# A change to a kernel

A Trainium2 kernel in raw Bass. Each change is traced through the code before it is run; then its result is given, and at the end why.

## The inputs

From the reference program:

~~~python
kernel_name = 'mk_gnn_preln_d1_gnn_r8_0f360e'
_drawn_inputs = setup_inputs
def setup_inputs(seed: int=0):
    np.random.seed(seed)
    _w = jnp.asarray
    def _rec_inputs():
        import jax
        import jax.numpy as jnp
        _gk = jax.random.key(seed)
        x = -0.0009044 + 1 * jax.random.normal(jax.random.fold_in(_gk, 1), (12500, 16), jnp.float32)
        src = jax.random.randint(jax.random.fold_in(_gk, 2), (400000,), 0, 12500, jnp.int32)
        dst = jnp.minimum((12500 * jax.random.uniform(jax.random.fold_in(_gk, 3), (400000,)) ** 2.0).astype(jnp.int32), 99999)
        _o = jnp.argsort(dst, stable=True)
        src = src[_o]
        dst = dst[_o]
        edge_attr_64 = -2.32664e-05 + 0.999985 * jax.random.normal(jax.random.fold_in(_gk, 12), (400000, 64), jnp.float32)
        edge_weight1 = jax.random.uniform(jax.random.fold_in(_gk, 13), (400000, 1), jnp.float32, 0.0, 1)
        return (x, src, dst, edge_attr_64, edge_weight1)
    x, src, dst, edge_attr_64, edge_weight1 = _rec_inputs()
    def _L0_gnn_setup():
        import jax, jax.numpy as jnp
        import numpy as np
        N_NODES = 12500
        N_EDGES = 800000
        H = 16
        RF_DIM = 64
        key = jax.random.key(seed)
        ks = jax.random.split(key, 7)
        feat = jax.random.normal(ks[0], (N_NODES, H), dtype=jnp.float32)
        review_feat = jax.random.normal(ks[1], (N_EDGES, RF_DIM), dtype=jnp.float32)
        edge_w = jax.random.uniform(ks[2], (N_EDGES, 1), dtype=jnp.float32)
        src_idx = jax.random.randint(ks[3], (N_EDGES,), 0, N_NODES, dtype=jnp.int32)
        dst_idx = jax.random.randint(ks[4], (N_EDGES,), 0, N_NODES, dtype=jnp.int32)
        b1 = float(np.sqrt(6.0 / (H + H)))
        W_node = jax.random.uniform(ks[5], (H, H), minval=-b1, maxval=b1, dtype=jnp.float32)
        b2 = float(np.sqrt(6.0 / (H + RF_DIM)))
        W_review = jax.random.uniform(ks[6], (H, RF_DIM), minval=-b2, maxval=b2, dtype=jnp.float32)
        return {'feat': feat, 'review_feat': review_feat, 'edge_w': edge_w, 'src_idx': src_idx, 'dst_idx': dst_idx, 'W_node': W_node, 'W_review': W_review}
    _L0_gnn_all = _L0_gnn_setup()
    _L0_gnn_in = {k: v for k, v in _L0_gnn_all.items() if k in ('W_node', 'W_review')}
    del _L0_gnn_all
    return {'x': x, 'src': src, 'dst': dst, 'edge_attr_64': edge_attr_64, 'edge_weight1': edge_weight1, 'L0_gnn_W_node': _L0_gnn_in['W_node'], 'L0_gnn_W_review': _L0_gnn_in['W_review']}
def setup_inputs(seed=0):
    import zlib
    import numpy as np
    out = dict(_drawn_inputs(seed))
    spreads = {}
    factors = {}
    for name, (base, spread) in spreads.items():
        noise = np.random.default_rng([zlib.crc32(name.encode()), seed]).standard_normal(out[name].shape)
        drawn = base * np.exp(spread * noise) if base else spread * noise
        out[name] = jnp.asarray(drawn.astype(out[name].dtype))
    for name, factor in factors.items():
        out[name] = (out[name] * factor).astype(out[name].dtype)
    return out
~~~

## The kernel

This version passes the check below. Parts that the changes do not touch are left out, as marked.

~~~python
from contextlib import ExitStack
import concourse.bass as bass
from concourse import mybir
ALU = mybir.AluOpType
ACT = mybir.ActivationFunctionType
AX = mybir.AxisListType
F32 = mybir.dt.float32
I32 = mybir.dt.int32
F16 = mybir.dt.float16
U8 = mybir.dt.uint8
P = 128
J = 5
GROUP = J * P
WINDOW = 64
EPS = 1e-5
# ... lines 16 to 23 stand in the diff
LOW = NA * P
STEPS = 16
RANKS = P // STEPS
WIDTH = (4, 6, 7, 7, 7, 8, 8, 8, 8, 8, 8, 8, 7, 7, 6, 5)
BACK = (12.0, 10.0, 12.0, 13.0, 12.0, 14.5, 15.0, 15.5, 16.25, 17.5, 17.0, 16.5, 15.0, 16.0, 14.0, 13.0)
WIDEST = 8
COPIES = [sum(w > WIDEST // 2 for w in WIDTH[:x]) for x in range(STEPS + 1)]
# ... lines 31 to 36 stand in the diff
START = [start_of(j) for j in range(P)]
BLOCKS = STEPS // 2
COLS = 2 * RANKS
HOT = COLS * LISTS + 4
# ... lines 41 to 58 stand in the diff
    src: bass.AP,
    dst: bass.AP,
    edge_attr: bass.AP,
# ... lines 62 to 65 left out
):
    N, H = x.shape
    E, R = edge_attr.shape
    F = R + H
    FS = R + 2 * H
    C = LISTS
    NP = N // C
    TILES = E // P
    NG = TILES // J
    NQ = GATHERED * GROUPS
    NSG = SORTED * GROUPS
# ... lines 77 to 83 stand in the diff
    BLOCK = 32
    QB = NPAD // (4 * BLOCK)
    ROUNDS = 7
    RB = QB // ROUNDS
    LAST = (N - 3 * QB * BLOCK) // BLOCK
    REST_ROWS = N - (3 * QB + LAST) * BLOCK
    assert QB == ROUNDS * RB and 0 < REST_ROWS and QB - RB < LAST < QB
    def by_blocks(dram, sbuf, low, high):
# ... lines 92 to 96 left out
        if high == QB:
            yield (dram[N - REST_ROWS:N, :], sbuf[3 * BLOCK:3 * BLOCK + REST_ROWS, LAST, :])
    with ExitStack() as ctx:
        def sb(name, shape, dt=F32):
            return ctx.enter_context(nc.sbuf_tensor(name, shape, dt))
        def sem(name):
            return ctx.enter_context(nc.semaphore(name))
        acc_raw = sb("acc", [P, N + WINDOW])
        acc = acc_raw[0:FS, :]
        base_row = acc_raw[FS:FS + 1, 0:NG].bitcast(I32)
        rel_t = sb("rel_t", [P, TILES])
# ... lines 108 to 115 stand in the diff
        low_all = sb("low_all", [P, 2, HOT], F16)
        big = sb("big", [P, 2 * NA * HOT // 2 + P * H])
        masked = sb("masked", [C, RANKS, FOLD, H])
        hot = big[:, 0:NA * HOT].bitcast(F16).rearrange("p (k a n) -> p k a n", k=2, a=NA)
        found_h = big[0:C, NA * HOT:NA * HOT + P * H].rearrange("p (j f) -> p j f", f=H)
# ... lines 121 to 126 left out
        beyond = big[0:C, NA * HOT:NA * HOT + SORTED * P].rearrange("p (u j) -> p u j", j=P)
        x_blocks = big[:, at:at + QB * H].rearrange("p (k f) -> p k f", f=H)
        out_sb = big[:, at + QB * H:at + 2 * QB * H].rearrange("p (k f) -> p k f", f=H)
# ... lines 130 to 137 stand in the diff
        mid = sb("mid", [P, RS * J * (FS + WINDOW + WINDOW // 2)])
        vals_s = mid[:, 0:RS * J * FS].rearrange("p (s j f) -> p s j f", s=RS, f=FS)
        sel_s = mid[:, RS * J * FS:RS * J * (FS + WINDOW)].rearrange("p (s j w) -> p s j w", s=RS, w=WINDOW)
        hit_s = mid[:, RS * J * (FS + WINDOW):].bitcast(F16).rearrange("p (s j w) -> p s j w", s=RS, w=WINDOW)
        x_sb = mid[0:C, 0:NP * H].rearrange("p (i f) -> p i f", f=H)
        xc = mid[0:C, NP * H:2 * NP * H].rearrange("p (i f) -> p i f", f=H)
        sq = mid[0:C, 2 * NP * H:3 * NP * H].rearrange("p (i f) -> p i f", f=H)
# ... lines 145 to 152 stand in the diff
        iota_i = sel_p[:, 0, 0:2, :].rearrange("p j w -> p (j w)").bitcast(I32)
        back_row = sel_p[:, 0, 2:4, :].rearrange("p j w -> p (j w)")
        start_row = sel_p[:, 3, 0:2, :].rearrange("p j w -> p (j w)")
        stat = sel_p[0:C, 1:3].rearrange("p s j w -> p (s j w)")[:, 0:4 * NP].rearrange("p (k i) -> p k i", k=4)
        iota = sb("iota", [P, P])
        edge_no = sb("edge_no", [P, P], F16)
        own_i = sb("own_i", [P, NA], I32)
        own = sb("own", [P, NA])
        digit = sb("digit", [P, WIDEST], F16)
        width_row = sb("width_row", [P, P])
        top_row = sb("top_row", [P, P])
        zeros = sb("zeros", [P, H])
        ones = sb("ones", [P, P])
        w_rows = sb("w_rows", [H, FS])
        w_cols = sb("w_cols", [FS, BLOCK])
        span = sb("span", [C, 3, J])
        reach = sb("reach", [1, 4])
        reach_i = sb("reach_i", [1, 1], I32)
        over = sb("over", [P, 2])
        turn = sb("turn", [P, 8])
# ... lines 173 to 176 left out
        found = [ctx.enter_context(nc.psum_tensor(f"found{i}", [P, 2 * BANK], F32)) for i in range(2)]
# ... lines 178 to 186 left out
        digits_made = sem("digits_made")
# ... lines 188 to 214 left out
        begun_sp, begun_pool, begun_act, begun_dve, begun_pe = [sem(f"begun_{e}") for e in ("sp", "pool", "act", "dve", "pe")]
# ... lines 216 to 230 left out
        perm_in = sem("perm_in")
        unsorted = sem("unsorted")
        h_placed = sem("h_placed")
        ea_s = [sem(f"ea_s{s}") for s in range(RS)]
        ea_p = [sem(f"ea_p{s}") for s in range(RP)]
        h_in = [sem(f"h_in{s}") for s in range(RP)]
        hit_s_in = sem("hit_s_in")
        hit_p_in = sem("hit_p_in")
        sel_s_in = sem("sel_s_in")
        sel_p_in = sem("sel_p_in")
        summed_s = sem("summed_s")
        summed_p = sem("summed_p")
        acc_step = sem("acc_step")
# ... lines 244 to 262 left out
        HALF_F = H // 2
        def groups_ahead(x):
            return SUMS[x + 2] if x + 2 < STEPS else SUMS[x + 2 - STEPS]
        def groups_unsorted(x):
            return SUMS[x + 1] if x + 1 < STEPS else []
        def seg_p(x):
            return seg[x % 2][0:F, 0:WINDOW]
        def seg_s(g):
            x = step_of(g)
            n = 1 + g - SUMS[x][0]
            return seg[x % 2][0:FS, n * WINDOW:(n + 1) * WINDOW]
        def edge_of(g):
# ... lines 275 to 280 stand in the diff
        @block.sync
        def _(sp):
# ... lines 283 to 285 left out
            sp.dma_start(src_place[:, GATHERED:, :], src_tiles[:, GATHERED:, :]).then_inc(src_in, 16)
            sp.dma_start(src_place[:, 0:GATHERED, :], src_tiles[:, 0:GATHERED, :]).then_inc(rest_in, 16)
# ... lines 288 to 293 left out
            for i in range(2):
                sp.dma_start(h_ext[i * NPAD + N:(i + 1) * NPAD, :], zeros[0:NPAD - N, :]).then_inc(h_second, 16)
            sp.dma_start(low_dram[:, SORTED * P * LISTS:], zeros[0:1, 0:2].bitcast(F16)).then_inc(low_stored, 16)
            sp.wait_ge(h_done, 1)
            sp.dma_start(h_ext[0:N, :].rearrange("(p i) f -> p i f", p=C), xc).then_inc(h_stored, 16)
            sp.dma_start(h_ext[NPAD:NPAD + N, :].rearrange("(p i) f -> p i f", p=C), xc).then_inc(h_second, 16)
# ... lines 300 to 302 left out
            def load_low(u, b, slot):
                nc.sync.dma_start(low_all[:, slot, :], low_dram[:, bass.ds(u * (P * LISTS) + b * (COLS * LISTS), HOT)].to_broadcast([P, HOT])
                             ).then_inc(low_in[slot], 16)
            def load_s(u, g):
                rows = edge_attr[bass.ds((u + GATHERED) * (LISTS * P) + g * GROUP, GROUP), :]
                sp.dma_start(vals_s[:, g % RS, :, 0:R], rows.rearrange("(j e) f -> e j f", j=J)).then_inc(ea_s[g % RS], 16)
            def load_p(q, slot):
                rows = edge_attr[bass.ds(q * GROUP, GROUP), :]
                sp.dma_start(vals_p[:, slot, :, 0:R], rows.rearrange("(j e) f -> e j f", j=J)).then_inc(ea_p[slot], 16)
            end = sp.alloc_register("end_sp")
            sp.reg_mov(end, 1 << 20)
            with sp.Fori(0, end) as ps:
                sp.wait_ge(pass_open, ps + 1)
                sp.sem_inc(begun_sp, 1)
                roll = sp.value_load(turn_i[0:1, 0:1], min_val=0, max_val=ROUNDS_SRC - 1)
                sp.dma_start(h_rows.rearrange("p (k f) -> p k f", f=H),
                             h_ext[bass.ds(roll * (SHIFT * P), NPAD), :].rearrange("(k p) f -> p k f", p=P)).then_inc(h_back, 16)
                for q in range(RP):
                    load_p(q, q)
                sp.wait_ge(digits_made, 2)
                for g in range(RS):
                    load_s(0, g)
                def low_ahead(u, x, next_u):
                    b = x // 2
                    sp.wait_ge(hot_in, ps * (SORTED * BLOCKS) + u * BLOCKS + b + 1)
                    sp.sem_inc(begun_sp, 1)
                    if b + 2 < BLOCKS:
                        load_low(u, b + 2, b % 2)
                    else:
                        load_low(next_u, b + 2 - BLOCKS, b % 2)
# ... lines 333 to 339 stand in the diff
                    if g + RS < GROUPS:
                        load_s(u, g + RS)
                    else:
                        load_s(u + 1, g + RS - GROUPS)
# ... lines 344 to 364 stand in the diff
                sp.wait_ge(reach_done, ps + 1)
                sp.sem_inc(begun_sp, 1)
                sp.reg_load(end, reach_i[0:1, 0:1])
            loops = passes_on(sp)
            ahead = sp.snap(loops * (SORTED * BLOCKS // 2 * 16) + 16)
            sp.wait_ge(low_in[0], ahead)
# ... lines 371 to 376 stand in the diff
                for dram, place in by_blocks(out, out_sb, low_round * RB, high_round * RB):
                    sp.dma_start(dram, place).then_inc(out_stored, 16)
# ... lines 379 to 381 left out
        def _(pool):
# ... lines 383 to 390 left out
            nc.gpsimd.iota(iota_i, pattern=[[1, P]], base=0, channel_multiplier=0).then_inc(rows_made, 1)
            nc.gpsimd.iota(own_i[:], pattern=[[P, NA]], base=0, channel_multiplier=1)
            for x in range(STEPS):
                nc.gpsimd.memset(width_row[:, x * RANKS:(x + 1) * RANKS], float(WIDTH[x]))
# ... lines 395 to 401 left out
            nc.gpsimd.memset(acc, 0.0).then_inc(acc_step, 1)
# ... lines 403 to 406 left out
            with pool.Fori(0, end) as ps:
                pool.wait_ge(pass_open, ps + 1)
                pool.wait_ge(h_back, ps * 16 + 16)
                pool.sem_inc(begun_pool, 1)
                nc.gpsimd.tensor_copy(table[:, 0].rearrange("p k f -> p (k f)"), h_rows).then_inc(top_done, 1)
                pool.wait_ge(top_done, ps + 1)
                pool.sem_inc(begun_pool, 1)
                nc.gpsimd.tensor_tensor(table[:, 1].rearrange("p k f -> p (k f)"), h_rows,
                                        table[:, 0].rearrange("p k f -> p (k f)"), ALU.subtract).then_inc(table_done, 1)
                for q in range(NQ):
                    if q >= RP:
                        pool.wait_ge(summed_p, ps * NQ + (q - RP + 1))
                        pool.sem_inc(begun_pool, 1)
                    for j in range(J):
# ... lines 421 to 423 left out
                        ).then_inc(h_in[q % RP], 16)
                pool.wait_ge(reach_done, ps + 1)
                pool.sem_inc(begun_pool, 1)
                pool.reg_load(end, reach_i[0:1, 0:1])
        @block.scalar
        def _(act):
            act.wait_ge(src_in, 16)
            nc.scalar.copy(src_f[:, GATHERED * P:], src_i[:, GATHERED * P:]).then_inc(src_float, 1)
# ... lines 432 to 434 left out
            nc.scalar.copy(src_f[:, 0:GATHERED * P], src_i[:, 0:GATHERED * P]).then_inc(src_float, 1)
# ... lines 436 to 446 left out
            nc.scalar.copy(w_cols[:, 0:H], turn_bank[FIRST_W % 4][0:FS, 0:H]).then_inc(placed, 1)
# ... lines 448 to 460 left out
            for b in range(2):
                nc.scalar.dma_start(low_all[:, b, :], low_dram[:, b * COLS * LISTS:b * COLS * LISTS + HOT].to_broadcast([P, HOT])
# ... lines 463 to 472 left out
            with act.Fori(0, end) as ps:
                def weigh(sel, hit, tile):
                    for j in range(J):
                        last = nc.scalar.activation(sel[:, j, :], hit[:, j, :], ACT.Copy, scale=wgt_t[:, bass.ds(tile + j, 1)])
# ... lines 477 to 483 stand in the diff
                def place_h(u, g):
                    act.wait_ge(unsorted, ps * NSG + u * GROUPS + SUMS[step_of(g)][-1] + 1)
                    nc.scalar.copy(vals_s[:, g % RS, :, R:FS],
                                   edge_of(g).rearrange("p (q f) -> p q f", f=2 * H)).then_inc(h_placed, 1)
                def round_ranks(u):
                    for i in range(2):
                        act.wait_ge(ranks_turned, ps * (2 * SORTED) + u * 2 + i + 1)
# ... lines 491 to 500 stand in the diff
                round_ranks(0)
                with act.Fori(0, SORTED - 1) as t:
# ... lines 503 to 517 stand in the diff
                act.wait_ge(reach_done, ps + 1)
                act.sem_inc(begun_act, 1)
                act.reg_load(end, reach_i[0:1, 0:1])
        @block.vector
        def _(dve):
# ... lines 523 to 527 left out
            dve.sem_inc(pass_open, 1)
            dve.wait_ge(x_in, 16)
            link(nc.vector.tensor_reduce(stat[:, 0, :], x_sb, AX.X, ALU.add))
            link(nc.vector.tensor_scalar(stat[:, 1, :], stat[:, 0, :], 1.0 / H, None, ALU.mult))
            link(nc.vector.tensor_tensor(xc, x_sb, stat[:, 1, :].unsqueeze(2).to_broadcast([C, NP, H]), ALU.subtract))
            link(nc.vector.tensor_tensor(sq, xc, xc, ALU.mult))
            link(nc.vector.tensor_reduce(stat[:, 0, :], sq, AX.X, ALU.add))
            nc.vector.tensor_scalar(stat[:, 1, :], stat[:, 0, :], 1.0 / H, EPS, ALU.mult, ALU.add).then_inc(var_done, 1)
# ... lines 536 to 543 left out
            nc.vector.scalar_tensor_tensor(out=xc, in0=xc, scalar=0.0,
                                           in1=stat[:, 3, :].unsqueeze(2).to_broadcast([C, NP, H]),
                                           op0=ALU.max, op1=ALU.mult).then_inc(h_done, 1)
# ... lines 547 to 564 left out
            nc.vector.tensor_scalar(w_rows[:, R:FS], w_rows[:, R:FS], 1.0 / SCALE, None, ALU.mult).then_inc(w_scaled, 1)
# ... lines 566 to 569 left out
            link(nc.vector.tensor_scalar(start_row, start_row, ROUNDER, None, ALU.add))
            link(nc.vector.tensor_scalar(start_row, start_row, ROUNDER, None, ALU.subtract))
            link(nc.vector.tensor_scalar(top_row[:], width_row[:], float(-NA), float(CHUNKS), ALU.mult, ALU.add))
            link(nc.vector.tensor_tensor(start_row, start_row, top_row[:], ALU.min))
            link(nc.vector.tensor_scalar(start_row, start_row, float(P), None, ALU.mult))
            dve.wait_ge(turned, FIRST_W)
            link(nc.vector.tensor_scalar(node, key_a, 1.0 / P, 0.5 / P - 0.5, ALU.mult, ALU.add))
            link(nc.vector.tensor_scalar(node, node, ROUNDER, None, ALU.add))
            link(nc.vector.tensor_scalar(node, node, ROUNDER, None, ALU.subtract))
            nc.vector.scalar_tensor_tensor(out=key_b, in0=node, scalar=float(-P), in1=key_a, op0=ALU.mult, op1=ALU.add).then_inc(pos_done, 1)
# ... lines 580 to 583 left out
            link(nc.vector.tensor_scalar(temp, node, 0.0, float(NPAD), ALU.is_lt, ALU.mult))
            link(nc.vector.tensor_tensor(node, node, temp, ALU.add))
            link(nc.vector.tensor_scalar(temp, node, 1.0 / LOW, 0.5 / LOW - 0.5, ALU.mult, ALU.add))
            link(nc.vector.tensor_scalar(temp, temp, ROUNDER, None, ALU.add))
# ... lines 588 to 596 stand in the diff
            by_group = dst_f.rearrange("c (s e) -> c s e", s=J)
            link(nc.vector.tensor_reduce(span[:, 0, :], by_group, AX.X, ALU.min))
            link(nc.vector.tensor_reduce(span[:, 2, :], by_group, AX.X, ALU.max))
            nc.vector.tensor_tensor(span[:, 1, :], span[:, 2, :], span[:, 0, :], ALU.subtract).then_inc(span_done, 1)
            nc.vector.tensor_tensor(by_group, by_group, span[:, 0, :].unsqueeze(2).to_broadcast([C, J, GROUP]),
# ... lines 602 to 604 left out
            dve.wait_ge(digits_made, 2)
            dve.wait_ge(placed, FIRST_REL)
            dve.wait_ge(low_in[0], 16)
            for a in range(NA):
                last = hot_column(0, a)
            last.then_inc(hot_in, 1)
# ... lines 611 to 613 left out
            link(nc.vector.tensor_scalar(reach[:, 1:2], reach[:, 0:1], 1.0 / WINDOW, 0.5 / WINDOW - 0.5, ALU.mult, ALU.add))
# ... lines 615 to 620 left out
            with dve.Fori(0, end) as ps:
# ... lines 622 to 631 left out
                def mark(u):
                    nc.vector.tensor_tensor(mask[:], digit_now[:, bass.ds(u, 1), :].rearrange("p o j -> p (o j)").unsqueeze(1).to_broadcast([C, WIDEST, P]),
                                            digit[0:C, :].unsqueeze(2).to_broadcast([C, WIDEST, P]), ALU.is_equal).then_inc(mask_in, 1)
# ... lines 635 to 638 left out
                def mask_low(u, x):
                    before = ps * (SORTED * STEPS) + u * STEPS + x
                    dve.wait_ge(found_in, before + 1)
                    if x == 0:
                        dve.wait_ge(mask_in, ps * SORTED + u + 1)
                    dve.wait_ge(chosen, before)
                    nc.vector.tensor_tensor(masked[:], rows_of(x, 0, FOLD), masks_of(x, 0, FOLD), ALU.mult).then_inc(masked_low, 1)
                def copy_high(u, x):
# ... lines 647 to 649 left out
                    dve.sem_inc(begun_dve, 1)
                    nc.vector.copy_predicated(masked[:, :, 0:WIDTH[x] - FOLD, :], masks_of(x, FOLD, WIDTH[x]), rows_of(x, FOLD, WIDTH[x])).then_inc(masked_in, 1)
                def fold_four(u, x):
# ... lines 653 to 656 left out
                    nc.vector.tensor_tensor(masked[:, :, 0:2, :], masked[:, :, 0:2, :], masked[:, :, 2:4, :], ALU.add).then_inc(folded, 1)
                def fold_two(u, x):
                    dve.wait_ge(folded, ps * (SORTED * STEPS) + u * STEPS + (x + 1))
                    nc.vector.tensor_tensor(found_h[:, x * RANKS:(x + 1) * RANKS, :], masked[:, :, 0, :], masked[:, :, 1, :], ALU.add).then_inc(chosen, 1)
                def find_hits(hit, tile):
# ... lines 662 to 668 stand in the diff
                    pairs = pos_t[:, bass.ds(u, 1), g * J:(g + 1) * J, :].rearrange("p o q i -> p (o q) i")
                    nc.vector.tensor_tensor(perm[:, g % RS].rearrange("p q (e i) -> p q e i", i=2),
                                            edge_no[:].rearrange("p (e i) -> p e i", i=2).unsqueeze(1).to_broadcast([P, J, P // 2, 2]),
                                            pairs.unsqueeze(2).to_broadcast([P, J, P // 2, 2]),
                                            ALU.is_equal).then_inc(perm_in, 1)
                def add_p(q, x, before):
                    base = dve.value_load(base_row[0:1, bass.ds(q, 1)], min_val=0, max_val=N)
                    dve.wait_ge(summed_p, ps * NQ + q + 1)
                    dve.wait_ge(acc_step, before)
                    window = acc[0:F, bass.ds(base, WINDOW)]
                    nc.vector.scalar_tensor_tensor(out=window, in0=seg_p(x),
                                                   scalar=count_p[0:F, 0:1], in1=window, op0=ALU.mult, op1=ALU.add).then_inc(acc_step, 1)
                def add_s(u, g, before):
                    base = dve.value_load(base_row[0:1, bass.ds(u * GROUPS + (NQ + g), 1)], min_val=0, max_val=N)
                    dve.wait_ge(summed_s, ps * NSG + u * GROUPS + SUMS[step_of(g)][-1] + 1)
                    dve.wait_ge(acc_step, before)
                    window = acc[:, bass.ds(base, WINDOW)]
                    nc.vector.scalar_tensor_tensor(out=window, in0=seg_s(g),
                                                   scalar=count_s[0:FS, 0:1], in1=window, op0=ALU.mult, op1=ALU.add).then_inc(acc_step, 1)
                def split_ranks(u):
                    for i in range(2):
                        dve.wait_ge(ranks_turned, ps * (2 * SORTED) + u * 2 + i + 1)
                        dve.wait_ge(rank_top, ps * (2 * SORTED) + u * 2 + i + 1)
                        fs = slice(i * HALF_F, (i + 1) * HALF_F)
                        nc.vector.tensor_tensor(by_rank[:, 1, fs, :],
# ... lines 694 to 701 stand in the diff
                        mask_low(0, step - 1)
                        copy_high(0, step - 1)
# ... lines 704 to 732 stand in the diff
                    mark(u)
                    for step in range(STEPS):
# ... lines 735 to 742 left out
                            fold_two(u, step - 1)
                        for g in groups_unsorted((step + 1) % STEPS):
# ... lines 745 to 751 stand in the diff
                            hits_s(t if step + 2 < STEPS else t + 1, g)
                    mask_low(u, STEPS - 1)
                    copy_high(u, STEPS - 1)
                    fold_four(u, STEPS - 1)
                    fold_two(u, STEPS - 1)
                    add_of_p(STEPS - 1)
# ... lines 758 to 764 stand in the diff
                    nxt[0] += 1
                    ins.then_inc(next_step, 1)
                    dve.wait_ge(next_step, ps * NEXT + nxt[0])
                    dve.sem_inc(begun_dve, 1)
# ... lines 769 to 774 stand in the diff
                                                ).then_inc(next_step, 1)
                    if step == 1:
                        dve.wait_ge(next_step, ps * NEXT + 1)
                        nc.vector.tensor_reduce(over[0:C, 0:1], beyond.rearrange("p u j -> p (u j)"), AX.X, ALU.max).then_inc(over_found, 1)
                    if step == 4:
                        dve.wait_ge(over_all, ps + 1)
                        after(nc.vector.tensor_scalar(turn[:, 1:2], found[0][:, 0:1], 1.0, float(ROUNDS_SRC - 1), ALU.min, ALU.mult))
                        after(nc.vector.tensor_scalar(turn[:, 1:2], turn[:, 1:2], 1.0, None, ALU.add))
                        after(nc.vector.tensor_tensor(reach[:, 2:3], reach[:, 1:2], turn[0:1, 1:2], ALU.mult))
                        nc.vector.tensor_copy(reach_i[:], reach[:, 2:3]).then_inc(reach_done, 1)
                    if step == 5:
                        after(nc.vector.tensor_scalar(turn[:, 0:1], turn[:, 0:1], 1.0, None, ALU.add))
                        after(nc.vector.tensor_tensor(turn[:, 2:3], turn[:, 0:1], turn[:, 1:2], ALU.is_lt))
                        after(nc.vector.tensor_tensor(turn[:, 0:1], turn[:, 0:1], turn[:, 2:3], ALU.mult))
                        after(nc.vector.tensor_scalar(turn[:, 3:4], turn[:, 2:3], float(-WINDOW), float(WINDOW), ALU.mult, ALU.add))
# ... lines 790 to 797 stand in the diff
                    if step == 8:
                        after(nc.vector.tensor_tensor(beyond, digit_now[:], top_row[0:C, :].unsqueeze(1).to_broadcast([C, SORTED, P]), ALU.is_lt))
                    if step == 9:
                        after(nc.vector.scalar_tensor_tensor(out=digit_now[:], in0=beyond, scalar=100.0, in1=digit_now[:], op0=ALU.mult, op1=ALU.add))
                    if step:
# ... lines 803 to 814 stand in the diff
                    if step == STEPS - 2:
                        dve.wait_ge(hit_s_in, ps * NSG + NSG)
                        dve.wait_ge(hit_p_in, ps * NQ + NQ)
                        after(nc.vector.tensor_scalar(rel_t[:], rel_t[:], turn[:, 3:4], None, ALU.subtract))
                dve.wait_ge(acc_step, ps * NG + NG + 1)
                after(nc.vector.tensor_copy(count_p[:], turn[:, 6:7]))
                after(nc.vector.tensor_tensor(count_s[:], turn[:, 6:7], h_only[:], ALU.max))
                after(nc.vector.tensor_scalar(base_row, base_row, turn[FS:FS + 1, 3:4], float(N), ALU.add, ALU.min))
                assert nxt[0] == NEXT, nxt
                dve.wait_ge(x_again, ps * (16 * 5) + 16 * 5)
                dve.sem_inc(pass_open, 1)
                dve.wait_ge(reach_done, ps + 1)
                dve.sem_inc(begun_dve, 1)
                dve.reg_load(end, reach_i[0:1, 0:1])
            for r in range(ROUNDS):
# ... lines 830 to 836 left out
                nc.vector.tensor_tensor(out_sb[:, blocks, :], back[:, :, 0:H], x_blocks[:, blocks, :],
                                        ALU.add).then_inc(out_done, 1)
        @block.tensor
        def _(pe):
            pe.wait_ge(ident_done, 1)
            turns = [0]
            def turn_blocks(tiles):
# ... lines 844 to 847 left out
                for q, tile in enumerate(tiles):
                    last = nc.tensor.transpose(turn_bank[n % 4][:, q * C:(q + 1) * C], tile, ident[0:C, 0:C])
                last.then_inc(turned, 1)
# ... lines 851 to 858 left out
            nc.tensor.transpose(turn_bank[FIRST_W % 4][0:FS, 0:H], w_rows[:], ident[0:H, 0:H]).then_inc(turned, 1)
# ... lines 860 to 872 left out
            with pe.Fori(0, end) as ps:
                def look_up(u, x):
# ... lines 875 to 881 left out
                    for r in range(RANKS):
# ... lines 883 to 885 left out
                        for a in range(NA):
                            for part in range(2):
                                rows = table[:, part, first + a:first + a + NA * (WIDTH[x] - 1) + 1:NA, :]
                                last = nc.tensor.matmul(found[x % 2][:, r * P:r * P + n], hot[:, x // 2 % 2, a, col:col + P], rows,
                                                        start=(a == 0 and part == 0), stop=(a == NA - 1 and part == 1), skip_group_check=True)
                    last.then_inc(found_in, 1)
                def turn_ranks(u):
                    for i in range(2):
                        pe.wait_ge(chosen, ps * (SORTED * STEPS) + u * STEPS + STEPS)
                        for f in range(HALF_F):
                            last = nc.tensor.transpose(found[i][:, f * P:f * P + C], found_h[:, :, i * HALF_F + f], ident[0:C, 0:C])
                        last.then_inc(ranks_turned, 1)
                def unsort(u, g):
                    pe.wait_ge(perm_in, ps * NSG + u * GROUPS + g + 1)
                    for q in range(J):
                        last = nc.tensor.matmul(edge_of(g)[:, q * 2 * H:(q + 1) * 2 * H], perm[:, g % RS, q, :],
                                                by_rank[:, :, :, g * J + q].rearrange("p i f -> p (i f)"), start=True, stop=True)
# ... lines 903 to 914 stand in the diff
                    pe.wait_ge(sel_s_in, ps * NSG + u * GROUPS + g + 1)
                    pe.wait_ge(ea_s[g % RS], ps * (NSG // RS * 16) + u * (GROUPS // RS * 16) + (g // RS * 16 + 16))
                    pe.wait_ge(h_placed, ps * NSG + u * GROUPS + g + 1)
                    for j in range(J):
                        last = nc.tensor.matmul(seg_s(g), vals_s[:, g % RS, j, :], sel_s[:, g % RS, j, :],
# ... lines 920 to 938 stand in the diff
                        look_up(t + 1, step)
                        if step == 0:
                            pe.wait_ge(rank_in, ps * (2 * SORTED) + t * 2 + 2)
# ... lines 942 to 948 stand in the diff
                pe.wait_ge(rank_in, ps * (2 * SORTED) + 2 * SORTED)
# ... lines 950 to 958 stand in the diff
                        pe.wait_ge(over_found, ps + 1)
                        nc.tensor.matmul(found[0][:, 0:1], ones[0:C, :], over[0:C, 0:1], start=True, stop=True).then_inc(over_all, 1)
                pe.wait_ge(reach_done, ps + 1)
                pe.sem_inc(begun_pe, 1)
                pe.reg_load(end, reach_i[0:1, 0:1])
            loops = passes_on(pe)
            pe.wait_ge(acc_step, loops * NG + 1)
            for r in range(ROUNDS):
                for q in range(4):
                    first = (q * QB + r * RB) * BLOCK
                    last = nc.tensor.matmul(result[r][q * BLOCK:(q + 1) * BLOCK, 0:RB * BLOCK], w_cols[:],
                                            acc[:, first:first + RB * BLOCK], start=True, stop=True,
                                            tile_position=(0, q * BLOCK))
                last.then_inc(product, 1)
# ... lines 973 to 992 left out
~~~

## The check

Each version is built for the chip and then run in the instruction-level simulator with its race detector on. The run must end, and the outputs must be finite and agree with the reference within bounds. A version can fail by a data race, a semaphore race, a deadlock, NaN or inf, wrong values, a read of memory that it has not written, or a refusal by the build. The simulator fills memory that was never written with NaN and refuses most reads of bytes that still belong to an earlier tile.

## Change 1, to the kernel above

~~~diff
--- before.py
+++ after.py
@@ -16,8 +16,8 @@
 BANK = 512
 LISTS = 125
 CHUNK = 25 * P
-GATHERED = 10
-SORTED = 15
+GATHERED = 9
+SORTED = 16
 GROUPS = LISTS // J
 CHUNKS = 98
 NA = 4
@@ -31,6 +31,7 @@
 FOLD = WIDEST // 2
 SHIFT = 2 * NA
 ROUNDS_SRC = 12
+ZERO = 64
 def start_of(j):
     x = j // RANKS
     return int(min(max((49 * (2 * j + 1)) / 128 - BACK[x], 0) // 1, CHUNKS - NA * WIDTH[x]))
@@ -41,18 +42,20 @@
 SCALE = 8192.0
 ROUNDER = float(3 << 22)
 RS = 5
-RP = 8
-RH = 4
+RP = 7
+FIRST = 2
+PER_STEPS = STEPS - FIRST
 SUMS = [[]] + [list(range(25 * (x - 1) // 15, 25 * x // 15)) for x in range(1, STEPS)]
-REST = GATHERED * GROUPS - SORTED * STEPS
-PER_PHASE = STEPS + GROUPS
+PER_PHASE = PER_STEPS + GROUPS
+assert PER_STEPS % RP == 0
+def slot_of(x):
+    return (x - FIRST + 1) % RP
 def step_of(g):
     return [y for y in range(STEPS) if g in SUMS[y]][0]
-def place_p(x, last):
-    return min(x, REST if last else x) + sum(len(SUMS[y]) for y in range(x))
+def place_p(x):
+    return x - FIRST + sum(len(SUMS[y]) for y in range(x))
 def place_s(g, last):
-    x = step_of(g)
-    return min(x + 1, REST if last else x + 1) + g
+    return (0 if last else max(0, step_of(g) - FIRST + 1)) + g
 def bass_gnn_preln(
     nc: bass.Bass,
     x: bass.AP,
@@ -77,7 +80,7 @@
     QT = GATHERED * LISTS
     NPAD = CHUNKS * P
     assert E == C * CHUNK and TILES == (GATHERED + SORTED) * LISTS and N == C * NP
-    assert N <= NPAD <= N + WINDOW and REST > 0
+    assert N <= NPAD <= N + WINDOW and NQ == SORTED * PER_STEPS + 1
     h_ext = nc.dram_tensor("h_ext", (2 * NPAD, H), F32, kind="Internal").ap()
     low_dram = nc.dram_tensor("low_dram", (1, SORTED * P * LISTS + 4), F16, kind="Internal").ap()
     base_dram = nc.dram_tensor("base_dram", (2, NG), F32, kind="Internal").ap()
@@ -108,8 +111,8 @@
         wgt_t = sb("wgt_t", [P, TILES])
         idx_t = sb("idx_t", [P, QT], I32)
         pos_t = sb("pos_t", [P, SORTED, LISTS, 2], F16)
-        digit0 = sb("digit0", [C, SORTED, P], F16)
-        digit_now = sb("digit_now", [C, SORTED, P], F16)
+        digit0 = sb("digit0", [C, SORTED, P], U8)
+        digit_now = sb("digit_now", [C, SORTED, P], U8)
         table = sb("table", [P, 2, CHUNKS, H], F16)
         ident = sb("ident", [P, P])
         mask = sb("mask", [C, WIDEST, P], U8)
@@ -130,8 +133,8 @@
         turned_back = big[:, NA * HOT:NA * HOT + 2 * RB * BLOCK].rearrange("p (i k f) -> p i k f", i=2, f=BLOCK)
         assert at + 2 * QB * H <= NA * HOT
         key_a = src_f[:, GATHERED * P:].rearrange("p (u j) -> p u j", j=P)
-        by_rank_raw = sb("by_rank", [P, LISTS * H])
-        by_rank = by_rank_raw[:].bitcast(F16).rearrange("p (i f l) -> p i f l", i=2, f=H)
+        by_rank_raw = sb("by_rank", [P, max(LISTS * H, SORTED * P)])
+        by_rank = by_rank_raw[:, 0:LISTS * H].bitcast(F16).rearrange("p (i f l) -> p i f l", i=2, f=H)
         key_b = by_rank_raw[0:C, 0:SORTED * P].rearrange("p (u j) -> p u j", j=P)
         node = wgt_f[:, 0:SORTED * P].rearrange("p (u j) -> p u j", j=P)
         low_sb = by_rank_raw[:, 0:SORTED * LISTS // 2 + 1].bitcast(F16)[:, 0:SORTED * LISTS].rearrange("p (u l) -> p u l", l=LISTS)
@@ -145,8 +148,8 @@
         temp = mid[0:C, 0:SORTED * P].rearrange("p (u j) -> p u j", j=P)
         span_row = mid[0:1, RS * J * FS:RS * J * FS + 2 * NG].rearrange("p (k g) -> p k g", k=2)
         vals_p = sb("vals_p", [P, RP, J, F])
-        sel_p = sb("sel_p", [P, RH, J, WINDOW])
-        hit_p = sb("hit_p", [P, RH, J, WINDOW], F16)
+        sel_p = sb("sel_p", [P, RP, J, WINDOW])
+        hit_p = sb("hit_p", [P, RP, J, WINDOW], F16)
         perm_raw = sb("perm", [P, RS * P * J // 2])
         perm = perm_raw[:].bitcast(F16).rearrange("p (s q e) -> p s q e", s=RS, q=J)
         h_rows = perm_raw[:, 0:CHUNKS * H]
@@ -275,6 +278,10 @@
             x = step_of(g)
             n = g - SUMS[x][0]
             return edge_h[(x + 1) % 2][:, n * HP:(n + 1) * HP]
+        def groups_of(slot):
+            return -(-(NQ - slot) // RP)
+        def loads_of(slot):
+            return groups_of(slot) + 1
         def passes_on(eng):
             eng.wait_ge(reach_done, 1)
             return eng.value_load(reach_i[0:1, 0:1], min_val=1, max_val=ROUNDS_SRC * (N // WINDOW + 1))
@@ -333,7 +340,7 @@
                 def sums_p(q, x):
                     sp.wait_ge(summed_p, ps * NQ + q + 1)
                     sp.sem_inc(begun_sp, 1)
-                    load_p(q + RP, x % RP)
+                    load_p(q + RP, slot_of(x))
                 def sums_s(u, g):
                     sp.wait_ge(summed_s, ps * NSG + u * GROUPS + g + 1)
                     sp.sem_inc(begun_sp, 1)
@@ -344,21 +351,21 @@
                 for step in range(STEPS):
                     if step % 2 == 0:
                         low_ahead(0, step, 1)
-                    sums_p(step, step)
+                    if step >= FIRST - 1:
+                        sums_p(step - 1, step)
                 with sp.Fori(0, SORTED - 1) as t:
                     u_next = sp.snap((t + 2) % SORTED)
                     for step in range(STEPS):
                         if step % 2 == 0:
                             low_ahead(t + 1, step, u_next)
-                        sums_p((t + 1) * STEPS + step, step)
+                        if step >= FIRST:
+                            sums_p(t * PER_STEPS + (STEPS - FIRST + 1 + step - FIRST), step)
                         for g in SUMS[step]:
                             sums_s(t, g)
                 sp.wait_ge(ranks_turned, ps * (2 * SORTED) + 2 * SORTED)
                 for dram, place in by_blocks(x, x_blocks, 0, QB):
                     sp.dma_start(place, dram).then_inc(x_again, 16)
                 for step in range(STEPS):
-                    if SORTED * STEPS + step + RP < NQ:
-                        sums_p(SORTED * STEPS + step, step)
                     for g in SUMS[step]:
                         if g + RS < GROUPS:
                             sums_s(SORTED - 1, g)
@@ -371,6 +378,10 @@
             sp.sem_inc(begun_sp, 1)
             sp.wait_ge(low_in[1], ahead)
             sp.sem_inc(begun_sp, 1)
+            for slot in range(RP):
+                loads = sp.snap(loops * (loads_of(slot) * 16))
+                sp.wait_ge(ea_p[slot], loads)
+                sp.sem_inc(begun_sp, 1)
             stored = 0
             for low_round, high_round in ((0, 3), (3, 6), (6, ROUNDS)):
                 sp.wait_ge(out_done, high_round)
@@ -477,7 +488,7 @@
                     return last
                 def sel_of_p(q, x):
                     act.wait_ge(hit_p_in, ps * NQ + q + 1)
-                    weigh(sel_p[:, x % RH], hit_p[:, x % RH], q * J).then_inc(sel_p_in, 1)
+                    weigh(sel_p[:, slot_of(x)], hit_p[:, slot_of(x)], q * J).then_inc(sel_p_in, 1)
                 def sel_of_s(u, g):
                     act.wait_ge(hit_s_in, ps * NSG + u * GROUPS + g + 1)
                     weigh(sel_s[:, g % RS], hit_s[:, g % RS], u * LISTS + (QT + g * J)).then_inc(sel_s_in, 1)
@@ -491,10 +502,10 @@
                         nc.scalar.copy(by_rank[:, 0, i * HALF_F:(i + 1) * HALF_F, :],
                                        found[i][:].rearrange("p (f l) -> p f l", l=P)[:, :, 0:C]).then_inc(rank_top, 1)
                 act.wait_ge(pass_open, ps + 1)
-                sel_of_p(0, 0)
-                sel_of_p(1, 1)
+                sel_of_p(0, FIRST - 1)
                 for step in range(STEPS):
-                    sel_of_p(step + 2, step + 2)
+                    if step + 2 < STEPS:
+                        sel_of_p(step + 1, step + 2)
                     if step + 2 >= STEPS:
                         for g in groups_ahead(step):
                             sel_of_s(0, g)
@@ -503,15 +514,14 @@
                     for step in range(STEPS):
                         for g in SUMS[step]:
                             place_h(t, g)
-                        sel_of_p((t + 1) * STEPS + (step + 2), step + 2)
+                        if step + 2 < STEPS:
+                            sel_of_p(t * PER_STEPS + (STEPS - FIRST + 1 + step), step + 2)
                         for g in groups_ahead(step):
                             sel_of_s(t if step + 2 < STEPS else t + 1, g)
                     round_ranks(t + 1)
                 for step in range(STEPS):
                     for g in groups_unsorted(step):
                         place_h(SORTED - 1, g)
-                    if SORTED * STEPS + step + 2 < NQ:
-                        sel_of_p(SORTED * STEPS + step + 2, step + 2)
                     if step + 2 < STEPS:
                         for g in groups_ahead(step):
                             sel_of_s(SORTED - 1, g)
@@ -588,9 +598,9 @@
             link(nc.vector.tensor_scalar(temp, temp, ROUNDER, None, ALU.subtract))
             nc.vector.scalar_tensor_tensor(out=key_a, in0=temp, scalar=float(-LOW), in1=node, op0=ALU.mult, op1=ALU.add).then_inc(low_done, 1)
             nc.vector.tensor_copy(digit0[:], temp).then_inc(digits_made, 1)
-            nc.vector.tensor_copy(digit_now[:], temp).then_inc(digits_made, 1)
+            nc.vector.tensor_scalar(digit_now[:], temp, float(ZERO), None, ALU.add).then_inc(digits_made, 1)
             nc.vector.tensor_copy(own[:], own_i[:])
-            nc.vector.tensor_copy(digit[:], iota[:, 0:WIDEST])
+            nc.vector.tensor_scalar(digit[:], iota[:, 0:WIDEST], float(ZERO), None, ALU.add)
             link(nc.vector.tensor_copy(edge_no[:], iota[:]))
             dve.wait_ge(dst_in, 16)
             link(nc.vector.tensor_scalar(dst_f, dst_i, float(N), None, ALU.min))
@@ -662,7 +672,7 @@
                     return nc.vector.tensor_tensor(hit, iota[:, 0:WINDOW].unsqueeze(1).to_broadcast([P, J, WINDOW]),
                                                    rel_t[:, bass.ds(tile, J)].unsqueeze(2).to_broadcast([P, J, WINDOW]), ALU.is_equal)
                 def hits_p(q, x):
-                    find_hits(hit_p[:, x % RH], q * J).then_inc(hit_p_in, 1)
+                    find_hits(hit_p[:, slot_of(x)], q * J).then_inc(hit_p_in, 1)
                 def hits_s(u, g):
                     find_hits(hit_s[:, g % RS], u * LISTS + (QT + g * J)).then_inc(hit_s_in, 1)
                 def make_perm(u, g):
@@ -694,8 +704,7 @@
                                                 found[i][:].rearrange("p (f l) -> p f l", l=P)[:, :, 0:C],
                                                 by_rank[:, 0, fs, :], ALU.subtract).then_inc(rank_in, 1)
                 added = ps * NG + 1
-                hits_p(0, 0)
-                hits_p(1, 1)
+                hits_p(0, FIRST - 1)
                 mark(0)
                 for step in range(STEPS):
                     if step:
@@ -704,29 +713,33 @@
                     make_hot(0, step)
                     if step:
                         fold_four(0, step - 1)
-                        add_p(step - 1, step - 1, added + (step - 1))
+                        if step >= FIRST:
+                            add_p(step - 2, step - 1, added + (step - 2))
                         fold_two(0, step - 1)
                     if step == STEPS - 1:
                         for g in SUMS[1]:
                             make_perm(0, g)
-                    hits_p(step + 2, step + 2)
-                    if step + 2 >= STEPS:
+                    if step + 2 < STEPS:
+                        hits_p(step + 1, step + 2)
+                    else:
                         for g in groups_ahead(step):
                             hits_s(0, g)
                 mask_low(0, STEPS - 1)
                 copy_high(0, STEPS - 1)
                 fold_four(0, STEPS - 1)
                 fold_two(0, STEPS - 1)
-                add_p(STEPS - 1, STEPS - 1, added + (STEPS - 1))
+                add_p(STEPS - 2, STEPS - 1, added + (STEPS - 2))
                 split_ranks(0)
                 with dve.Fori(0, SORTED - 1) as t:
-                    added_t = dve.snap(ps * NG + t * PER_PHASE + (STEPS + 1))
+                    added_t = dve.snap(ps * NG + t * PER_PHASE + (PER_STEPS + 2))
                     u = t + 1
                     def add_of_p(x):
+                        if x < FIRST:
+                            return
                         if SUMS[x]:
                             dve.wait_ge(summed_s, ps * NSG + t * GROUPS + SUMS[x][-1] + 1)
                             dve.sem_inc(begun_dve, 1)
-                        add_p((t + 1) * STEPS + x, x, added_t + place_p(x, False))
+                        add_p(t * PER_STEPS + (STEPS - FIRST + 1 + x - FIRST), x, added_t + place_p(x))
                     def add_of_s(x, n):
                         if n < len(SUMS[x]):
                             add_s(t, SUMS[x][n], added_t + place_s(SUMS[x][n], False))
@@ -745,7 +758,8 @@
                             make_perm(t if step + 1 < STEPS else t + 1, g)
                         if step:
                             add_of_s(step - 1, 0)
-                        hits_p((t + 1) * STEPS + (step + 2), step + 2)
+                        if step + 2 < STEPS:
+                            hits_p(t * PER_STEPS + (STEPS - FIRST + 1 + step), step + 2)
                         if step:
                             add_of_s(step - 1, 1)
                         for g in groups_ahead(step):
@@ -758,7 +772,7 @@
                     add_of_s(STEPS - 1, 0)
                     add_of_s(STEPS - 1, 1)
                     split_ranks(u)
-                added = ps * NG + (STEPS + 1 + (SORTED - 1) * PER_PHASE)
+                added = ps * NG + (PER_STEPS + 2 + (SORTED - 1) * PER_PHASE)
                 u = SORTED - 1
                 nxt = [1]
                 def after(ins):
@@ -769,6 +783,8 @@
                 for step in range(STEPS + 1):
                     if step + 1 < STEPS:
                         for g in groups_unsorted(step + 1):
+                            if g >= RS:
+                                dve.wait_ge(unsorted, ps * NSG + u * GROUPS + g - RS + 1)
                             make_perm(u, g)
                     if step == 0:
                         nc.vector.tensor_tensor(beyond, digit0[:], width_row[0:C, :].unsqueeze(1).to_broadcast([C, SORTED, P]), ALU.is_ge
@@ -790,8 +806,8 @@
                     if step == 6:
                         after(nc.vector.tensor_copy(turn_i[:], turn[0:1, 0:1]))
                         after(nc.vector.tensor_scalar(turn[:, 6:7], turn[:, 0:1], 0.0, None, ALU.is_equal))
-                        after(nc.vector.tensor_scalar(turn[:, 4:5], turn[:, 0:1], -2.0, None, ALU.mult))
-                        after(nc.vector.tensor_scalar(turn[:, 5:6], turn[:, 6:7], -2000.0, -2.0, ALU.mult, ALU.add))
+                        after(nc.vector.tensor_scalar(turn[:, 4:5], turn[:, 0:1], -2.0, float(ZERO), ALU.mult, ALU.add))
+                        after(nc.vector.tensor_scalar(turn[:, 5:6], turn[:, 6:7], -2000.0, float(ZERO - 2), ALU.mult, ALU.add))
                     if step == 7:
                         after(nc.vector.tensor_scalar(top_row[:], width_row[:], turn[:, 5:6], None, ALU.add))
                         after(nc.vector.tensor_scalar(digit_now[:], digit0[:], turn[0:C, 4:5], None, ALU.add))
@@ -803,12 +819,8 @@
                         if SUMS[step - 1]:
                             dve.wait_ge(summed_s, ps * NSG + u * GROUPS + SUMS[step - 1][-1] + 1)
                             dve.sem_inc(begun_dve, 1)
-                        if step - 1 < REST:
-                            add_p(SORTED * STEPS + step - 1, step - 1, added + place_p(step - 1, True))
                         for g in SUMS[step - 1]:
                             add_s(u, g, added + place_s(g, True))
-                    if step + 2 < REST:
-                        hits_p(SORTED * STEPS + step + 2, step + 2)
                     if step + 2 < STEPS:
                         for g in groups_ahead(step):
                             hits_s(u, g)
@@ -903,12 +915,11 @@
                     last.then_inc(unsorted, 1)
                 def sum_p(q, turn_of_slot, x):
                     pe.wait_ge(sel_p_in, ps * NQ + q + 1)
-                    slot = x % RP
-                    in_pass = -(-(NQ - slot) // RP)
-                    pe.wait_ge(ea_p[slot], ps * (in_pass * 16) + turn_of_slot * 16 + 16)
-                    pe.wait_ge(h_in[slot], ps * (in_pass * J * 16) + turn_of_slot * (J * 16) + J * 16)
+                    slot = slot_of(x)
+                    pe.wait_ge(ea_p[slot], ps * (loads_of(slot) * 16) + turn_of_slot * 16 + 16)
+                    pe.wait_ge(h_in[slot], ps * (groups_of(slot) * J * 16) + turn_of_slot * (J * 16) + J * 16)
                     for j in range(J):
-                        last = nc.tensor.matmul(seg_p(x), vals_p[:, slot, j, :], sel_p[:, x % RH, j, :],
+                        last = nc.tensor.matmul(seg_p(x), vals_p[:, slot, j, :], sel_p[:, slot_of(x), j, :],
                                                 start=(j == 0), stop=(j == J - 1))
                     last.then_inc(summed_p, 1)
                 def sum_s(u, g):
@@ -920,19 +931,19 @@
                                                 start=(j == 0), stop=(j == J - 1))
                     last.then_inc(summed_s, 1)
                 def bank_free(before, x, last):
-                    if x >= 2:
-                        added = (place_s(SUMS[x - 2][-1], last) if SUMS[x - 2] else place_p(x - 2, last)) + 1
-                        pe.wait_ge(acc_step, before + added)
+                    if x >= 2 and SUMS[x - 2]:
+                        pe.wait_ge(acc_step, before + place_s(SUMS[x - 2][-1], last) + 1)
                 pe.wait_ge(pass_open, ps + 1)
                 pe.wait_ge(table_done, ps + 1)
                 for step in range(STEPS):
                     look_up(0, step)
-                    if step >= 2:
-                        pe.wait_ge(acc_step, ps * NG + (1 + step - 1))
-                    sum_p(step, step // RP, step)
+                    if step - 2 >= FIRST - 1:
+                        pe.wait_ge(acc_step, ps * NG + (1 + step - 2))
+                    if step >= FIRST - 1:
+                        sum_p(step - 1, (step - 1) // RP, step)
                 turn_ranks(0)
                 with pe.Fori(0, SORTED - 1) as t:
-                    added_t = pe.snap(ps * NG + t * PER_PHASE + (STEPS + 1))
+                    added_t = pe.snap(ps * NG + t * PER_PHASE + (PER_STEPS + 2))
                     for step in range(STEPS):
                         if step < 2:
                             pe.wait_ge(rank_in, ps * (2 * SORTED) + t * 2 + step + 1)
@@ -942,7 +953,9 @@
                         for g in groups_unsorted(step):
                             unsort(t, g)
                         bank_free(added_t, step, False)
-                        sum_p((t + 1) * STEPS + step, t * 2 + 2 + step // RP, step)
+                        if step >= FIRST:
+                            q = STEPS - FIRST + 1 + step - FIRST
+                            sum_p(t * PER_STEPS + q, t * (PER_STEPS // RP) + q // RP, step)
                         for g in SUMS[step]:
                             sum_s(t, g)
                     turn_ranks(t + 1)
@@ -950,9 +963,7 @@
                 for step in range(STEPS):
                     for g in groups_unsorted(step):
                         unsort(SORTED - 1, g)
-                    bank_free(ps * NG + (STEPS + 1 + (SORTED - 1) * PER_PHASE), step, True)
-                    if step < REST:
-                        sum_p(SORTED * STEPS + step, SORTED * 2 + step // RP, step)
+                    bank_free(ps * NG + (PER_STEPS + 2 + (SORTED - 1) * PER_PHASE), step, True)
                     for g in SUMS[step]:
                         sum_s(SORTED - 1, g)
                     if step == 2:
~~~

### Trace

1. The hunks in order.
 - Constants: `GATHERED` 9, `SORTED` 16, `ZERO = 64`, `RP = 7`, `RH` gone, `FIRST = 2`, `PER_STEPS = 14`. `slot_of` is added; `place_p` and `place_s` are redefined.
 - Assertion on `NQ`.
 - `digit0` and `digit_now` become U8.
 - `by_rank_raw` is widened; `sel_p` and `hit_p` go from 4 slots to 7.
 - `groups_of` and `loads_of` are added.
 - SP: `sums_p` is re-indexed, leaves the last phase, and final `ea_p` waits appear.
 - ACT: `sel_of_p` is re-indexed.
 - DVE: digits are biased by `ZERO`; `hits_p`, `add_p` and `added` are re-indexed; an `unsorted` wait is added; threshold constants change.
 - PE: `sum_p`, `bank_free` and the acc_step waits are re-indexed.

2. Counts. GROUPS = 25, so NQ = 225, NSG = 400, NG = 625. The assertion holds: 16*14+1 = 225, and 14 % 7 = 0. SUMS is [], [0], [1,2], [3,4], [5], [6,7], ... [23,24].

3. Does each q meet its slot? In the first phase q = step-1 for steps 1..15, so q is 0..14; `slot_of(x) = (x-1) % 7` equals q % 7. In the loop q = 14t+13+x for x = 2..15. At t=0, x=2, q = 15 and slot 1; at t=7, x=9, q = 120 and slot 1; at t=14, x=15, q = 224 and slot 0. All equal q % 7, which the pool's `h_in[q % RP]` uses. `hits_p` and `sel_of_p` at x = step+2 give the same q. PE's turn is 2t + q//7 with q = 15..28, equal to (14t+q)//7. Closed.

4. Load counts. SP loads q = 0..6, then `load_p(q + RP, ...)` after every sum, up to q = 231. Rows stop at 232*640 = 148480, below 400000. Slot 0 has 33 groups and 34 loads, the others 32 and 33; `loads_of` agrees. Each reload waits on `summed_p` for its slot, so one load per slot is in flight. The surplus load meets the end wait `loops * (loads_of(slot) * 16)`.

5. Can the surplus load overlap the next pass's `load_p(q, q)`? On a second pass both write one slot and nothing printed waits on `ea_p` between them; the Trainium skill states that two DMAs on one queue are not ordered and that one semaphore per in-flight slot is needed. This may be a hazard if `end` exceeds 1. `end` is the window count times 1 or 12. dst is 12500*u², at least about 16 edges per node on average, so 640 edges span about 40 nodes, under 64: one window pass. The factor 12 needs a digit outside WIDTH (`over`). Keys of form src*128+position, split by `key_b`, indicate ranks sorted by source. A 32-chunk window in the middle is about ±3.7 sigma, and the irregular WIDTH and BACK look fitted to the data. Whether the 125 added tiles hold an outlier cannot be settled from the text. This stays the open risk.

6. acc_step. The memset gives 1 and the first phase 15 adds, so 16 = PER_STEPS+2. Each loop phase adds 14+25 = 39, 15 phases give 585, the last 25: 16+585+25 = 626 = NG+1. Within a phase: group 0 at place 0, p at x=2 place 1, group 1 place 2, group 2 place 3, p at x=3 place 4. DVE issues in that order. Closed.

7. Segment banks. First phase, step 3 rewrites seg[1] and waits for acc_step 2, meaning q=0 was added. In the loop, x=3 waits for group 0, place 0+1; x=4 waits for group 2, place 3+1. At x=2 no wait is left, but seg[0]'s last user is x=14 of the previous phase. PE has waited on `rank_in`, raised by `split_ranks` after `add_of_s(STEPS-1,..)`, whose acc_step wait already covers x=14. For x=1 against x=15, `split_ranks`, whose `rank_in` PE has waited on, follows the add on DVE, a strict FIFO. Last phase: place is g, with same-step groups only. Closed.

8. perm reuse after `if x < FIRST: return` drops waits for x=1. Loop step 2 makes perm for group 5, slot 0, needing unsort(t,0) done. `mask_low(u, 1)` waits `found_in` from look_up step 1, issued by PE after unsort at step 0, and matmuls complete in program order. Step 3's groups 6,7 need 1,2, unsorted at PE step 1, before look_up step 2. The exact position of mask_low in the loop is left out, but fold_two for the same step stands before `make_perm` and depends on it. In the last phase there are no lookups; the added `unsorted` wait for g-5 replaces this order.

9. hit and sel rings. `hits_p(q)` follows an add that waited for summed_p well past q-7: at first-phase step 8 it writes q=9 after q=6 was summed, needing q=2. The PE sum implies ACT's read of hit and PE's read of sel finished. For hit_s, group 5 at step 2 needs group 0: `add_of_s(1,0)` waits `summed_s` before it.

10. Deadlock? PE step s waits for DVE's add of q=s-3 at DVE step s-1, which needs PE step s-2. Loop: DVE step 2 needs sum_s(0) from PE step 1, which needs perms from DVE step 0. No cycle.

11. Digits. node lies in 0..12543, so digit is 0..24, biased 64..88. `digit` becomes 64..71, matching. On later turns the minimum is 64-22 = 42 and the marked maximum below 188, all within U8. Thresholds move by the same 64. `digit0` stays unbiased against `width_row`. Mixed-dtype operands convert to fp32 on DVE; the operands are all SBUF.

12. Views. `beyond` needs 16*128 = 2048 words after NA*HOT; big has P*H = 2048, exact. `key_b` needs 2048 words, given by the max. `temp` fits in 4800. low_sb needs 1001 words.

13. Space, bytes per partition: acc 50256, rel_t and wgt_t 25000, idx_t 4500, pos_t 8000, digits 4096, table 6272, ident and mask 1536, low_all 8016, big 40256, masked 2048, by_rank 8192, mid 19200, vals_p 11200, sel_p 8960, hit_p 4480, perm 6400: 208412. Small printed tensors add about 3050, giving about 211460. The usable space is about 212,800 (the skill's about 208 KiB). The four left-out lines at 173-176 hold small names such as the counts and turn_i; padding still leaves room. The growth itself is 768.

14. Multi-semaphore waits: the end loop pairs each wait with `sem_inc`; the unsorted wait precedes a plain DVE instruction. `nxt` is unchanged because no `after` call was added or removed. Setup reuse of sel_p slots 0..3 is read by DVE before `hits_p`, which gates ACT.

15. Weighing. The printed accounting agrees everywhere. The riskiest accesses are the perm rewrite without add_of_p(1), closed by the `found_in` wait and the new `unsorted` wait, and the surplus load, which is in doubt only if a second pass runs. Space is tight but fits. The forecast is a pass, with a race on multiple passes as the main alternative.

Verdict before the run: it passes the check (chance of passing: 79 in 100).

### Result

The version passed the check. It also gave the right result on a Trainium2 chip.

## Why change 1 passed

A near version failed with a data race:

~~~text
RaceCondition: Single-core race (core 0)
WRITE(perm) without proper synchronization with prior op READ(perm) which is PE instruction #21608, but this WRITE is only synchronized with PE instructions through #21607.
Prior Instruction I-14145 :  PE Matmult wait:S[perm_in]>=R[PE_tmp_14142] out=[dt.float32@edge_h0_set:[[512, 128], [1, 32]]] in=[dt.float16@by_rank_set:[[4096, 128], [125, 32]], dt.float16@perm_set:[[3200, 128], [1, 128]]] start_tensor_calc=True stop_tensor_calc=True tile_size=(128, 128) tile_position=(0, 0) 
[cut]
~~~

From that version to this one:

~~~diff
--- before.py
+++ after.py
@@ -784,4 +784,6 @@
                     if step + 1 < STEPS:
                         for g in groups_unsorted(step + 1):
+                            if g >= RS:
+                                dve.wait_ge(unsorted, ps * NSG + u * GROUPS + g - RS + 1)
                             make_perm(u, g)
                     if step == 0:
~~~

The place most likely to break is the `perm` ring in the last phase. Slots are `g % RS` with RS = 5, so `make_perm(u, 5)` at DVE step 2 overwrites group 0's slot, which `unsort(SORTED - 1, 0)` reads at PE step 0.

Before the change, the last phase's `add_p` at DVE step 1 waited for `summed_p` from PE step 0, a sum issued after that unsort. The change removes it. `SUMS[0]` is empty, so step 1 has no `summed_s` wait either. The `rank_in` chain does not help, because PE is the side that waits there.

From DVE step 3 on, step s needs the groups of `SUMS[s-1]` unsorted, and the previous step's `summed_s` wait on `SUMS[s-2]` already follows them in PE order. The hole is therefore group 5 over group 0. The new `dve.wait_ge(unsorted, ...)` closes it: for g = 5 in the first pass it waits for 15*25 + 1 = 376, the count that unsort raises.

The near version lacks only that wait. Its message names a `perm` write against a PE Matmult reading `perm` into `edge_h0`, gated by `perm_in`, with synchronization one instruction short. That fits the first matmul of the group 0 unsort; the exact pair is likely, since the message prints no slot. The rule, that a rewrite on one engine needs a wait covering another engine's earlier read, comes from the message and the code.

The trace in hindsight. The forecast was right. Step 8 decided it: it found that the last phase has no lookups and named the `unsorted` wait for g-5. It did not say that the order lost there was the removed `add_p` at step 1, nor that only group 5 is exposed.

Step 13 gives "The growth itself is 768". Recounted from the changed tensors it is 768 bytes: -500 + 500 - 3584 + 192 - 1600 + 3840 + 1920. The listed total of 208412 stands.

Steps 8 and 13 touched left-out lines. The build settles the space doubt. Step 5's doubt about the surplus load on a second pass is not settled by this run: the passing version has that code, and no printed line shows the run made more than one pass.

To carry over. When a phase's work is removed, list for each ring buffer the waits that went with it, and test the first reuse of a slot separately, since an empty first group can leave that one reuse without any wait.
